# A change to a kernel

A Trainium2 kernel in raw Bass. Each change is traced through the code before it is run; then its result is given, and at the end why.

## The inputs

From the reference program:

~~~python
kernel_name = 'mk_seq_postln_d1_jaxref_r8_62df2b'
~~~

The reference program's inputs, by name, type and shape:

~~~text
L0_attn_x: float32 [2, 2048, 128]
L0_attn_Wq: float32 [4, 128, 128]
L0_attn_bq: float32 [4, 128]
L0_attn_Wk: float32 [4, 128, 128]
L0_attn_bk: float32 [4, 128]
L0_attn_Wv: float32 [4, 128, 128]
L0_attn_bv: float32 [4, 128]
L0_attn_Wo: float32 [4, 128, 128]
L0_attn_bo: float32 [4, 128]
L0_attn_ln1_s: float32 [4, 128]
L0_attn_ln1_b: float32 [4, 128]
L0_attn_W1: float32 [4, 128, 512]
L0_attn_b1: float32 [4, 512]
L0_attn_W2: float32 [4, 512, 128]
L0_attn_b2: float32 [4, 128]
L0_attn_ln2_s: float32 [4, 128]
L0_attn_ln2_b: float32 [4, 128]
L0_ffn_W_fc: float32 [512, 128]
L0_ffn_ln_w: float32 [512]
L0_ffn_ln_b: float32 [512]
L0_ffn_W_proj: float32 [128, 512]
~~~

## The kernel

This version passes the check below. Parts that the changes do not touch are left out, as marked.

~~~python
from contextlib import ExitStack
import concourse.bass as bass
from concourse import mybir
P = 128
LAYERS = 4
BATCHES = 2
SEQ = 2048
TOKENS = BATCHES * SEQ
BANK = 512
PAIR = 2 * BANK
PAIRS = TOKENS // PAIR
PAIRS_PER_BATCH = PAIRS // BATCHES
FF = 512
FT = FF // P
ROW = 128
ROWS_PER_PAIR = PAIR // ROW
ROWS = PAIRS_PER_BATCH * ROWS_PER_PAIR
STEPS = LAYERS * BATCHES
LOW = 32
ZEPS = 1e-6
BLOCK_EPS = 1e-6
OUTER_EPS = 1e-5
F32 = mybir.dt.float32
F32R = mybir.dt.float32r
I32 = mybir.dt.int32
ALU = mybir.AluOpType
ACT = mybir.ActivationFunctionType
AX = mybir.AxisListType
WQ, WK, WV, WO, W1, W2 = 0, P, 2 * P, 3 * P, 4 * P, 4 * P + FF
PAR = W2 + FF
BQ, BK, BV, BO, LN1S, LN1B = range(6)
B2, LN2S, LN2B = range(3)
NATT, NOUT = 6, 3
LAYER_COLS = PAR + NATT + NOUT + FT
QKV = 3 * P
RSQRT_STEPS = 9
FOLD_STEPS = 7
RING = 4
ORDER = [("k", 0), ("v", 0), ("q", 0), ("k", 1), ("v", 1), ("q", 1), ("f", 0), ("fold", 0), ("o", 0), ("o", 1),
         ("f", 1), ("c1", 0), ("c2", 0), ("c1", 1), None, ("v1", 0), ("v1", 1), ("r1", 0),
         None, ("r1", 1), ("h", 0, 0), None, ("h", 0, 1), None, ("h", 0, 2), ("h", 0, 3), ("c2", 1), ("r2", 0),
         ("h", 1, 0), ("v2", 1), ("h", 1, 1), ("h", 1, 2), ("h", 1, 3), None, None, ("r2", 1)]
assert len(ORDER) % RING == 0
OF_STEP_BEFORE = ("f", "c2", "v2", "r2")
HIDDEN = [[("h", p, j) for j in range(FT)] for p in range(PAIRS)]
TURNS = [("f2", 2), ("f2+", 2), ("cx", 0), ("cx", 1), ("f2", 3), ("f2+", 3), ("vx", 0), ("c2", 2), ("c2", 3),
         ("rx", 0), ("rx", 1), ("v2", 1)] + HIDDEN[0] + HIDDEN[1]
TURNS += [("r2", 2), ("r2", 3), ("f", 0), ("f+", 0), ("cx", 2), ("cx", 3), ("g", 0), ("vx", 1), ("g", 1), ("f", 1),
          ("rx", 2), ("rx", 3), ("f+", 1), ("rf", 0)] + HIDDEN[2]
TURNS += [("rf", 1)] + HIDDEN[3] + [("cz", 0), ("g", 2), ("f", 2), ("f+", 2), ("rf", 2), ("g", 3), ("f", 3), ("f+", 3)]
TURNS += [("rf", 3), ("cz", 1), ("vz", 0), ("cz", 2), ("cz", 3), ("rz", 0), ("rz", 1), ("vz", 1), ("rz", 2), ("rz", 3)]
LAST = [key for key in TURNS if key[0][-1] != "+"]
def build(nc, x_in, layers_in, fc_in, proj_in, ffn_ln_in, out):
    with ExitStack() as ctx:
        def sb(name, shape, dt=F32):
            return ctx.enter_context(nc.sbuf_tensor(name, shape, dt))
        def sem(name):
            return ctx.enter_context(nc.semaphore(name))
        x = sb("x", [P, TOKENS])
        xh = sb("xh", [P, TOKENS], F32R)
        xl = sb("xl", [P, TOKENS], F32R)
        y = sb("y", [P, TOKENS])
        s = y
        yc = sb("yc", [P, TOKENS])
        h = sb("h", [P, 2, FT * PAIR])
        sq1 = sb("sq1", [P, 2, PAIR])
        sq2 = sb("sq2", [P, 2, PAIR])
        a1 = sb("a1", [P, 2, PAIR])
        a2 = sb("a2", [P, 2, PAIR])
        kw = sb("kw", [P, 2, PAIR])
        qw = sb("qw", [P, 2, PAIR])
        kk = sb("kk", [P, 2, PAIR])
        raw = sb("raw", [P, LAYER_COLS])
        wh = sb("wh", [P, QKV + FF], F32R)
        wl = sb("wl", [P, QKV + FF], F32R)
        w2 = sb("w2", [P, FF])
        wo = sb("wo", [P, P])
        wo_kv = sb("wo_kv", [P, P])
        att = sb("att", [P, NATT])
        outp = sb("outp", [P, NOUT])
        b1 = sb("b1", [P, FT])
        minus_b = sb("minus_b", [P, 2])
        b_plus = sb("b_plus", [P, 2])
        ksum = sb("ksum", [P, PAIRS_PER_BATCH])
        kvsum = sb("kvsum", [P, PAIRS_PER_BATCH])
        fold = sb("fold", [P, FOLD_STEPS])
        bias_o = sb("bias_o", [P, 1])
        vv = sb("vv", [ROWS, ROW])
        tf = sb("tf", [ROWS, ROW])
        ry = sb("ry", [ROWS, ROW])
        mu = sb("mu", [ROWS, ROW])
        rr1 = sb("rr1", [LOW + ROWS, ROW], F32R)
        rr2 = sb("rr2", [LOW + ROWS_PER_PAIR, 2, ROW], F32R)
        rr3 = sb("rr3", [LOW + ROWS, ROW], F32R)
        center = sb("center", [P, P], F32R)
        slide = sb("slide", [P, 2 * ROWS - 1])
        slide_ff = sb("slide_ff", [P, 2 * ROWS - 1])
        ones = sb("ones", [P, P])
        ones_ff = sb("ones_ff", [P, P])
        pick = sb("pick", [LOW + ROWS, ROWS, P], F32R)
        fc = sq2[:, 0, 0:FF]
        proj = sq2[:, 0, FF:2 * FF]
        tern = sq2[:, 1, 0:FF]
        ffn_norm = sb("ffn_norm", [P, 2 * FT])
        tfc = sb("tfc", [P, FF], F32R)
        pw = sb("pw", [P, FF])
        gam = sb("gam", [P, 2, 4])
        cb = sb("cb", [P, 1])
        tile = [ctx.enter_context(nc.psum_tensor(f"tile{n}", [P, PAIR], F32)) for n in range(RING)]
        att_in, w_in, ffn_in, stored = (sem(n) for n in ("att_in", "w_in", "ffn_in", "stored"))
        x_loaded = [sem(f"x_loaded_{p}") for p in range(PAIRS)]
        x_again = [sem(f"x_again_{n}") for n in range(BATCHES)]
        const_ready, zero_ready, g_part = (sem(n) for n in ("const_ready", "zero_ready", "g_part"))
        k_mm, v_mm, q_mm, fold_mm, o_mm, h_mm, f_mm, gam_mm, cb_mm, pw_mm, rf_mm, g_mm = (
            sem(n) for n in ("k_mm", "v_mm", "q_mm", "fold_mm", "o_mm", "h_mm", "f_mm", "gam_mm", "cb_mm", "pw_mm",
                             "rf_mm", "g_mm"))
        k_neg, k_exp, q_exp, s_ln, s_ready, o_once, o_ready, f_ready, h_ready, g_sq, p_out = (
            sem(n) for n in ("k_neg", "k_exp", "q_exp", "s_ln", "s_ready", "o_once", "o_ready", "f_ready", "h_ready",
                             "g_sq", "p_out"))
        att_ready, w_hi, w_lo, w1_hi, w1_lo, w2_ready, b_ready = (
            sem(n) for n in ("att_ready", "w_hi", "w_lo", "w1_hi", "w1_lo", "w2_ready", "b_ready"))
        k_round, k_ready, kv_ready, q_neg, q_round, q_max, folded, bias_ready = (
            sem(n) for n in ("k_round", "k_ready", "kv_ready", "q_neg", "q_round", "q_max", "folded", "bias_ready"))
        tern_step, gam_step, s_sum, moment, y_step = (
            sem(n) for n in ("tern_step", "gam_step", "s_sum", "moment", "y_step"))
# ... lines 126 to 131 left out
        def cols(n, p):
            return slice(n * SEQ + p * PAIR, n * SEQ + (p + 1) * PAIR)
        def bank_cols(n, p, at, width):
            return slice(n * SEQ + p * PAIR + at, n * SEQ + p * PAIR + at + width)
        def ge(eng, sem, value):
            if not isinstance(value, int) or value > 0:
                eng.wait_ge(sem, value)
        def slot_of(key):
            return ORDER.index(key) % RING
        def last_slot_of(key):
            return LAST.index(key) % RING
        def reader(t, key):
            kind, p = key[0], key[1]
            of_t = 2 * t + p + 1
            of_b = 2 * (t - 1) + p + 1
            return {
                "k": (k_ready, of_t), "v": (kv_ready, of_t), "q": (q_max, of_t), "o": (o_once, of_t),
                "fold": (bias_ready, t + 1), "h": (h_ready, 2 * FT * t + p * FT + key[-1] + 1),
                "c1": (yc_ready["1"], of_t), "v1": (rsqrt["1"], (of_t - 1) * RSQRT_STEPS + 1),
                "r1": (x_norm["1"], 3 * t + 2 + p), "f": (f_ready, of_b), "c2": (yc_ready["2"], of_b),
                "v2": (rsqrt["2"], (t - 1) * RSQRT_STEPS + 1), "r2": (x_norm["2"], of_b),
            }[kind]
        def last_reader(key):
            kind, p = key[0], key[1]
            if kind == "h":
                return h_ready, 2 * FT * STEPS + p * FT + key[-1] + 1
            if kind[0] in "cvr" and kind[1] in "2xz":
                k = kind[1]
                first = 2 * STEPS - PAIRS if k == "2" else 0
                calls = STEPS - 1 if k == "2" else p
                return {"c": (yc_ready[k], first + p + 1), "v": (rsqrt[k], calls * RSQRT_STEPS + 1),
                        "r": (x_norm[k], first + p + 1)}[kind[0]]
            return {"f2": (f_ready, 2 * STEPS - PAIRS + p + 1), "f": (p_out, p + 1), "rf": (y_step, p + 1),
                    "g": (moment, 3 * p + 2)}[kind]
        block = ctx.enter_context(nc.Block())
        @block.sync
        def _(sp):
            def load_x(p):
                sp.dma_start(x[:, p * PAIR:(p + 1) * PAIR], x_in[:, p * PAIR:(p + 1) * PAIR]).then_inc(x_loaded[p], 16)
            sp.dma_start(raw[:, 0:W1], layers_in[0][:, 0:W1]).then_inc(att_in, 16)
            sp.dma_start(raw[:, PAR:], layers_in[0][:, PAR:]).then_inc(att_in, 16)
# ... lines 173 to 186 left out
            for p in range(PAIRS):
                sp.wait_ge(x_norm["z"], p + 1)
                sp.dma_start(out[:, p * PAIR:(p + 1) * PAIR], x[:, p * PAIR:(p + 1) * PAIR]).then_inc(stored, 16)
            sp.wait_ge(stored, 16 * PAIRS)
        @block.gpsimd
        def _(pool):
# ... lines 193 to 219 left out
            def low_sums(n, done):
                for p in range(PAIRS_PER_BATCH):
                    c = cols(n, p)
                    pool.wait_ge(y_hi["2"], done + p + 1)
                    pool.tensor_tensor(xl[:, c], y[:, c], xh[:, c].bitcast(F32), ALU.subtract).then_inc(y_lo["2"], 1)
            def low_parts(n, t):
                low_sums(n, 2 * (t - 1))
                for p in range(PAIRS_PER_BATCH):
                    pool.wait_ge(x_new["2"], 2 * (t - 1) + p + 1)
                    pool.tensor_tensor(xl[:, cols(n, p)], x[:, cols(n, p)], xh[:, cols(n, p)].bitcast(F32),
                                       ALU.subtract).then_inc(x_lo["2"], 1)
            with pool.Fori(0, LAYERS - 1) as i:
                low_parts(0, 2 * i + 1)
                low_parts(1, 2 * i + 2)
            low_sums(0, 2 * (STEPS - 2))
            low_sums(1, 2 * (STEPS - 1))
            for p in range(PAIRS):
                pool.wait_ge(h_ready, 2 * FT * STEPS + p * FT + 2)
                if p >= 2:
                    pool.wait_ge(g_mm, 2 * (p - 1))
                pool.tensor_tensor(kw[:, p % 2, :], h[:, p % 2, 0:PAIR], h[:, p % 2, PAIR:2 * PAIR],
                                   ALU.add).then_inc(g_part, 1)
                for j in range(2, FT):
                    pool.wait_ge(h_ready, 2 * FT * STEPS + p * FT + j + 1)
                    pool.wait_ge(g_part, p * (FT - 1) + j - 1)
                    pool.tensor_tensor(kw[:, p % 2, :], kw[:, p % 2, :], h[:, p % 2, j * PAIR:(j + 1) * PAIR],
                                       ALU.add).then_inc(g_part, 1)
        @block.scalar
        def _(act):
            def squares(k, slot, n, p, done, reuse=None):
                act.wait_ge(c_mm[k], done + 1)
                if reuse is not None:
                    act.wait_ge(var_mm[k], reuse)
                act.activation(squares_of[k][:, p, :], tile[slot][:, :], ACT.Square).then_inc(sq_ready[k], 1)
                act.activation(yc[:, cols(n, p)], tile[slot][:, :], ACT.Copy).then_inc(yc_ready[k], 1)
            def step(t, n, layer, attend=True, left=True):
                def exps(p):
                    m = 2 * t + p
                    act.wait_ge(k_mm, m + 1)
                    act.activation(kw[:, p, :], tile[slot_of(("k", p))][:, :], ACT.Relu, bias=minus_b[:, 1:2],
                                   scale=-1.0).then_inc(k_neg, 1)
                    act.wait_ge(k_neg, m + 1)
                    act.activation(kw[:, p, :], kw[:, p, :], ACT.Exp, scale=-1.0).then_inc(k_exp, 1)
                    act.wait_ge(q_mm, m + 1)
                    act.activation(qw[:, p, :], tile[slot_of(("q", p))][:, :], ACT.Relu, bias=minus_b[:, 0:1],
                                   scale=-1.0).then_inc(q_neg, 1)
                    act.wait_ge(q_neg, m + 1)
                    act.activation(qw[:, p, :], qw[:, p, :], ACT.Exp, scale=-1.0).then_inc(q_exp, 1)
                def shares(p):
                    act.wait_ge(folded, t * FOLD_STEPS + 3)
                    act.wait_ge(q_max, 2 * t + p + 1)
                    act.activation(s[:, cols(n, p)], s[:, cols(n, p)], ACT.Ln, bias=1.0,
                                   scale=fold[:, 2:3]).then_inc(s_ln, 1)
                def shares_out(p):
                    act.wait_ge(s_ln, 2 * t + p + 1)
                    act.activation(s[:, cols(n, p)], s[:, cols(n, p)], ACT.Exp, scale=-1.0).then_inc(s_ready, 1)
                if attend:
                    act.preload_act_table_set("natural_log_exp_and_others")
                    act.wait_ge(b_ready, 2 * (layer + 1))
                    exps(0)
                    exps(1)
                    shares(0)
                    shares_out(0)
                    shares(1)
                    shares_out(1)
                def fed(p):
                    act.wait_ge(f_mm, 2 * (t - 1) + p + 1)
                    act.activation(a2[:, p, :], tile[slot_of(("f", p))][:, :], ACT.Gelu_apprx_tanh,
                                   bias=outp[:, B2:B2 + 1]).then_inc(f_ready, 1)
                def up(p, js):
                    for j in js:
                        act.wait_ge(h_mm, 2 * FT * t + p * FT + j + 1)
                        act.activation(h[:, p, j * PAIR:(j + 1) * PAIR], tile[slot_of(("h", p, j))][:, :],
                                       ACT.Gelu_apprx_tanh, bias=b1[:, j:j + 1]).then_inc(h_ready, 1)
                if left:
                    fed(0)
                if attend:
                    act.wait_ge(bias_ready, t + 1)
                    for p in range(2):
                        act.wait_ge(o_mm, 2 * t + p + 1)
                        act.activation(a1[:, p, :], tile[slot_of(("o", p))][:, :], ACT.Gelu_apprx_tanh,
                                       bias=bias_o[:, 0:1]).then_inc(o_once, 1)
                        act.wait_ge(o_once, 2 * t + p + 1)
                        act.activation(a1[:, p, :], a1[:, p, :], ACT.Gelu_apprx_tanh).then_inc(o_ready, 1)
                squares("1", slot_of(("c1", 0)), n, 0, 2 * t)
                if left:
                    squares("2", slot_of(("c2", 0)), 1 - n, 0, 2 * (t - 1))
                squares("1", slot_of(("c1", 1)), n, 1, 2 * t + 1)
                def first_high(p, at, width, turn):
                    c = bank_cols(n, p, at, width)
                    act.wait_ge(x_norm["1"], 3 * t + turn + 1)
                    act.activation(xh[:, c], yc[:, c], ACT.Identity, bias=att[:, LN1B:LN1B + 1]).then_inc(x_hi["1"], 1)
                if left:
                    fed(1)
                if attend:
                    first_high(0, 0, BANK, 0)
                    first_high(0, BANK, BANK, 1)
                    first_high(1, 0, PAIR, 2)
                    up(0, range(FT))
                if left:
                    squares("2", slot_of(("c2", 1)), 1 - n, 1, 2 * (t - 1) + 1)
                if attend:
                    up(1, range(FT))
            step(0, 0, 0, left=False)
            with act.Fori(0, LAYERS - 1) as i:
                step(2 * i + 1, 1, i)
                step(2 * i + 2, 0, i + 1)
            step(STEPS - 1, 1, LAYERS - 1)
            def last_fed(p):
                m = 2 * STEPS - PAIRS + p
                act.wait_ge(f_mm, m + 1)
                act.activation(a2[:, p % 2, :], tile[last_slot_of(("f2", p))][:, :], ACT.Gelu_apprx_tanh,
                               bias=outp[:, B2:B2 + 1]).then_inc(f_ready, 1)
            def last_squares(k, p):
                first = 2 * STEPS - PAIRS if k == "2" else 0
                squares(k, last_slot_of((f"c{k}", p)), p // 2, p % 2, first + p, 1 if k != "2" and p >= 2 else None)
            def last_hidden(p):
                q = p % 2
                for j in range(FT):
                    act.wait_ge(h_mm, 2 * FT * STEPS + p * FT + j + 1)
                    if p >= 2 and j == 0:
                        act.wait_ge(f_mm, 2 * STEPS + p - 1)
                        act.wait_ge(g_part, (p - 1) * (FT - 1))
                    act.activation(h[:, q, j * PAIR:(j + 1) * PAIR], tile[last_slot_of(("h", p, j))][:, :],
                                   ACT.Gelu).then_inc(h_ready, 1)
            def hidden_squares(p):
                q = p % 2
                if p >= 2:
                    act.wait_ge(s_sum, (p - 1) * (FT - 1))
                    act.wait_ge(g_mm, 2 * (p - 1))
                for j, square in enumerate((a1, qw, kk, a2)):
                    act.wait_ge(h_ready, 2 * FT * STEPS + p * FT + j + 1)
                    act.activation(square[:, q, :], h[:, q, j * PAIR:(j + 1) * PAIR], ACT.Square).then_inc(g_sq, 1)
            def projected(p):
                act.wait_ge(f_mm, 2 * STEPS + p + 1)
                act.activation(yc[:, cols(p // 2, p % 2)], tile[last_slot_of(("f", p))][:, :], ACT.Copy).then_inc(p_out, 1)
            last_fed(2)
            last_squares("x", 0)
            last_squares("x", 1)
            last_fed(3)
            last_squares("2", 2)
            last_squares("2", 3)
            last_hidden(0)
            last_hidden(1)
            hidden_squares(0)
            hidden_squares(1)
            projected(0)
            last_squares("x", 2)
            last_squares("x", 3)
            projected(1)
            last_hidden(2)
            hidden_squares(2)
            last_hidden(3)
            hidden_squares(3)
            last_squares("z", 0)
            projected(2)
            projected(3)
            last_squares("z", 1)
            last_squares("z", 2)
            last_squares("z", 3)
        @block.vector
        def _(dve):
            def rsqrt_of(k, call, src, rows, high, low, eps, variance=None):
                base = call * RSQRT_STEPS
                v, f, r = (z[0:rows, :] for z in (vv, tf, ry))
                if variance is None:
                    dve.tensor_scalar(v, src, eps, None, ALU.add).then_inc(rsqrt[k], 1)
                else:
                    variance(rsqrt[k])
                dve.wait_ge(rsqrt[k], base + 1)
                dve.tensor_scalar(r.bitcast(I32), v.bitcast(I32), -0.5, float(0x5F3759DF), ALU.mult,
                                  ALU.add).then_inc(rsqrt[k], 1)
                dve.wait_ge(rsqrt[k], base + 2)
                dve.tensor_tensor(f, r, r, ALU.mult).then_inc(rsqrt[k], 1)
                dve.wait_ge(rsqrt[k], base + 3)
                dve.scalar_tensor_tensor(f, f, -0.5, v, ALU.mult, ALU.mult).then_inc(rsqrt[k], 1)
                dve.wait_ge(rsqrt[k], base + 4)
                dve.scalar_tensor_tensor(r, f, 1.5, r, ALU.add, ALU.mult).then_inc(rsqrt[k], 1)
                dve.wait_ge(rsqrt[k], base + 5)
# ... lines 399 to 409 left out
            def normed(k, c, rstd, pairs, done, scale, shift=None, parts=None):
                dve.wait_ge(r_mm[k], pairs)
                dve.wait_ge(yc_ready[k], pairs)
                dve.scalar_tensor_tensor(x[:, c], yc[:, c], scale, rstd, ALU.mult, ALU.mult).then_inc(x_norm[k], 1)
                dve.wait_ge(x_norm[k], done + 1)
                if parts is not None:
                    dve.tensor_scalar(xh[:, c], x[:, c], 0.0 if shift is None else shift, None, ALU.add).then_inc(x_hi[k], 1)
                    dve.wait_ge(x_hi[k], parts + 1)
                if shift is not None:
                    dve.tensor_scalar(x[:, c], x[:, c], shift, None, ALU.add).then_inc(x_new[k], 1)
            def split_sum(n, p, done):
                dve.wait_ge(y_ready["2"], done + 1)
                dve.tensor_copy(xh[:, cols(n, p)], y[:, cols(n, p)]).then_inc(y_hi["2"], 1)
            def split_low(k, c):
                dve.tensor_tensor(xl[:, c], x[:, c], xh[:, c].bitcast(F32), ALU.subtract).then_inc(x_lo[k], 1)
# ... lines 425 to 438 left out
            def take_up(layer):
                dve.wait_ge(w_in, 16 * (layer + 1))
                dve.tensor_copy(wh[:, QKV:], raw[:, W1:W1 + FF]).then_inc(w1_hi, 1)
                dve.wait_ge(w1_hi, layer + 1)
                dve.tensor_tensor(wl[:, QKV:], raw[:, W1:W1 + FF], wh[:, QKV:].bitcast(F32), ALU.subtract).then_inc(w1_lo, 1)
                dve.tensor_copy(b1[:, :], raw[:, PAR + NATT + NOUT:LAYER_COLS]).then_inc(w1_lo, 1)
            def take_down(layer):
                dve.tensor_copy(w2[:, :], raw[:, W2:W2 + FF]).then_inc(w2_ready, 1)
                dve.tensor_copy(outp[:, :], raw[:, PAR + NATT:PAR + NATT + NOUT]).then_inc(w2_ready, 1)
                dve.wait_ge(w2_ready, 2 * (layer + 1))
            def weight_means():
                dve.wait_ge(ffn_in, 48)
                for n, w in enumerate((fc, proj)):
                    dve.tensor_reduce(gam[:, n, 0:1], w, AX.X, ALU.add, apply_absolute_value=True).then_inc(gam_step, 1)
            def ternary():
                dve.wait_ge(gam_mm, 1)
                sums_of_w = tile[slot_of(("c2", 0))]
                for n, (w, z) in enumerate(((fc, tfc), (proj, pw))):
                    base = 5 * n
# ... lines 458 to 467 left out
            def scaled_projection():
                dve.wait_ge(cb_mm, 1)
                dve.tensor_copy(cb[:, :], tile[slot_of(("f", 1))][:, 0:1]).then_inc(gam_step, 1)
                for j in range(FT):
                    dve.tensor_scalar(pw[:, j * P:(j + 1) * P], pw[:, j * P:(j + 1) * P], ffn_norm[:, j:j + 1], None,
                                      ALU.mult).then_inc(gam_step, 1)
                dve.wait_ge(gam_step, 3 + FT)
            def centered_projection():
                dve.wait_ge(pw_mm, 1)
                for j in range(FT):
                    dve.tensor_tensor(pw[:, j * P:(j + 1) * P], pw[:, j * P:(j + 1) * P], tile[slot_of(("v2", 1))][:, 0:P],
                                      ALU.subtract).then_inc(gam_step, 1)
            def step(t, n, layer, attend=True, left=True, next_layer=None, last=False):
                def keys(p):
                    m = 2 * t + p
                    k_tile, v_tile = (tile[slot_of((z, p))] for z in "kv")
                    dve.wait_ge(k_exp, m + 1)
                    dve.tensor_scalar(kw[:, p, :], kw[:, p, :], -1.0, 1.0, ALU.add, ALU.add).then_inc(k_round, 1)
                    dve.wait_ge(k_round, m + 1)
                    dve.scalar_tensor_tensor(kk[:, p, :], k_tile[:, :], b_plus[:, 1:2], kw[:, p, :], ALU.add,
                                             ALU.max, accum_out=ksum[:, p:p + 1]).then_inc(k_ready, 1)
                    dve.wait_ge(k_ready, m + 1)
                    dve.wait_ge(v_mm, m + 1)
                    dve.scalar_tensor_tensor(kk[:, p, :], v_tile[:, :], att[:, BV:BV + 1], kk[:, p, :], ALU.add,
                                             ALU.mult, accum_out=kvsum[:, p:p + 1]).then_inc(kv_ready, 1)
                def queries(p):
                    m = 2 * t + p
                    q_tile = tile[slot_of(("q", p))]
                    dve.wait_ge(q_exp, m + 1)
                    dve.tensor_scalar(qw[:, p, :], qw[:, p, :], -1.0, 1.0, ALU.add, ALU.add).then_inc(q_round, 1)
                    dve.wait_ge(q_round, m + 1)
                    dve.scalar_tensor_tensor(s[:, cols(n, p)], q_tile[:, :], b_plus[:, 0:1], qw[:, p, :], ALU.add,
                                             ALU.max).then_inc(q_max, 1)
                def fold_kv():
                    base = t * FOLD_STEPS
                    col = [fold[:, c:c + 1] for c in range(FOLD_STEPS)]
                    dve.wait_ge(kv_ready, 2 * t + 2)
                    dve.tensor_tensor(col[0], ksum[:, 0:1], ksum[:, 1:2], ALU.add).then_inc(folded, 1)
                    dve.tensor_tensor(col[1], kvsum[:, 0:1], kvsum[:, 1:2], ALU.add).then_inc(folded, 1)
                    dve.wait_ge(folded, base + 2)
                    dve.tensor_scalar(col[2], col[0], 1.0 / ZEPS, None, ALU.mult).then_inc(folded, 1)
                    dve.tensor_scalar(col[3], col[0], 2.0 ** -30, None, ALU.max).then_inc(folded, 1)
                    dve.wait_ge(folded, base + 4)
                    dve.reciprocal(col[4], col[3]).then_inc(folded, 1)
                    dve.wait_ge(folded, base + 5)
                    dve.tensor_tensor(col[5], col[1], col[4], ALU.mult).then_inc(folded, 1)
                    dve.wait_ge(folded, base + 6)
                    dve.tensor_scalar(wo_kv[:, :], wo[:, :], col[5], -1.0, ALU.mult, ALU.mult).then_inc(folded, 1)
                def constant_part():
                    dve.wait_ge(fold_mm, t + 1)
                    dve.tensor_tensor(bias_o[:, :], tile[slot_of(("fold", 0))][:, 0:1], att[:, BO:BO + 1],
                                      ALU.add).then_inc(bias_ready, 1)
                b = 1 - n
                if attend:
                    keys(0)
                    queries(0)
                    keys(1)
                    fold_kv()
                    queries(1)
                    constant_part()
                    if n == 0:
                        take_up(layer)
                def second_sum(p):
                    dve.wait_ge(f_ready, 2 * (t - 1) + p + 1)
                    dve.tensor_tensor(y[:, cols(b, p)], a2[:, p, :], x[:, cols(b, p)], ALU.add).then_inc(y_ready["2"], 1)
                    split_sum(b, p, 2 * (t - 1) + p)
                def second_rsqrt():
                    dve.wait_ge(var_mm["2"], t)
                    rsqrt_of("2", t - 1, tile[slot_of(("v2", 1))][0:ROWS_PER_PAIR, 0:ROW], ROWS_PER_PAIR,
                             rr2[0:ROWS_PER_PAIR, 1, :], rr2[LOW:LOW + ROWS_PER_PAIR, 1, :], BLOCK_EPS)
                def second_norm(p):
                    m = 2 * (t - 1) + p
                    normed("2", cols(b, p), tile[slot_of(("r2", p))][:, :], m + 1, m, outp[:, LN2S:LN2S + 1],
                           outp[:, LN2B:LN2B + 1], None if last else PAIRS + m)
                def first_scaled(p, at, width):
                    c = bank_cols(n, p, at, width)
                    dve.wait_ge(r_mm["1"], 2 * t + p + 1)
                    dve.wait_ge(yc_ready["1"], 2 * t + p + 1)
                    dve.scalar_tensor_tensor(yc[:, c], yc[:, c], att[:, LN1S:LN1S + 1], tile[slot_of(("r1", p))][:, at:at + width],
                                             ALU.mult, ALU.mult).then_inc(x_norm["1"], 1)
                def first_shifted(p, at, width, turn):
                    c = bank_cols(n, p, at, width)
                    dve.wait_ge(x_norm["1"], 3 * t + turn + 1)
                    dve.tensor_scalar(x[:, c], yc[:, c], att[:, LN1B:LN1B + 1], None, ALU.add).then_inc(x_new["1"], 1)
                def first_low(p, at, width, turn):
                    dve.wait_ge(x_new["1"], 3 * t + turn + 1)
                    dve.wait_ge(x_hi["1"], 3 * t + turn + 1)
                    split_low("1", bank_cols(n, p, at, width))
                if not left:
                    weight_means()
                if left:
                    second_sum(0)
                if attend:
                    for p in range(2):
                        dve.wait_ge(o_ready, 2 * t + p + 1)
                        dve.tensor_tensor(y[:, cols(n, p)], a1[:, p, :], x[:, cols(n, p)], ALU.add).then_inc(y_ready["1"], 1)
                if not left:
                    ternary()
                    scaled_projection()
                if attend:
                    for p, rows, rr in ((0, ROWS_PER_PAIR, rr2[:, 0, :]), (1, ROWS, rr1)):
                        dve.wait_ge(var_mm["1"], 2 * t + p + 1)
                        rsqrt_of("1", 2 * t + p, tile[slot_of(("v1", p))][0:rows, 0:ROW], rows, rr[0:rows, :],
                                 rr[LOW:LOW + rows, :], BLOCK_EPS)
                    first_scaled(0, 0, BANK)
                    first_shifted(0, 0, BANK, 0)
                    first_scaled(0, BANK, BANK)
                    first_low(0, 0, BANK, 0)
                    first_shifted(0, BANK, BANK, 1)
                    first_low(0, BANK, BANK, 1)
                    first_scaled(1, 0, PAIR)
                if left:
                    second_sum(1)
                if attend:
                    first_shifted(1, 0, PAIR, 2)
                    first_low(1, 0, PAIR, 2)
                if left:
                    second_norm(0)
                    if attend and n == 1 and next_layer is not None:
                        take_attention(next_layer)
                    second_rsqrt()
                    second_norm(1)
                else:
                    centered_projection()
                if attend and n == 0:
                    if left:
                        dve.wait_ge(x_new["2"], 2 * t)
                    take_down(layer)
            take_attention(0)
            for p in range(PAIRS_PER_BATCH):
                dve.wait_ge(x_loaded[p], 16)
                dve.tensor_copy(xh[:, cols(0, p)], x[:, cols(0, p)]).then_inc(x_hi["2"], 1)
                dve.wait_ge(x_hi["2"], p + 1)
                split_low("2", cols(0, p))
            step(0, 0, 0, left=False)
            with dve.Fori(0, LAYERS - 1) as i:
                step(2 * i + 1, 1, i, next_layer=i + 1)
                step(2 * i + 2, 0, i + 1)
            step(STEPS - 1, 1, LAYERS - 1, last=True)
            def last_sum(p):
                c = cols(p // 2, p % 2)
                dve.wait_ge(f_ready, 2 * STEPS - PAIRS + p + 1)
                dve.tensor_tensor(y[:, c], a2[:, p % 2, :], x[:, c], ALU.add).then_inc(y_ready["2"], 1)
                split_sum(p // 2, p % 2, 2 * STEPS - PAIRS + p)
            def outer_sum(p):
                c = cols(p // 2, p % 2)
                if p % 2 == 0:
                    dve.wait_ge(x_again[p // 2], 16)
                dve.wait_ge(x_new["2"], 2 * STEPS - PAIRS + p + 1)
                dve.tensor_tensor(y[:, c], y[:, c], x[:, c], ALU.add).then_inc(y_ready["x"], 1)
            def rsqrt_rows(k, b, call, eps):
                dve.wait_ge(var_mm[k], call + 1)
                rr = (rr1, rr3)[b]
                rsqrt_of(k, call, tile[last_slot_of((f"v{k}", b))][0:ROWS, 0:ROW], ROWS, rr[0:ROWS, :],
                         rr[LOW:LOW + ROWS, :], eps)
            def last_second(p):
                m = 2 * STEPS - PAIRS + p
                normed("2", cols(p // 2, p % 2), tile[last_slot_of(("r2", p))][:, :], m + 1, m, outp[:, LN2S:LN2S + 1],
                       outp[:, LN2B:LN2B + 1])
            def outer(p):
                c = cols(p // 2, p % 2)
                normed("x", c, tile[last_slot_of(("rx", p))][:, :], p + 1, p, 1.0, parts=p)
                split_low("x", c)
            def last_norm(p):
                normed("z", cols(p // 2, p % 2), tile[last_slot_of(("rz", p))][:, :], p + 1, p, 1.0)
            def square_sum(p):
                for j, square in enumerate((qw, kk, a2)):
                    m = p * (FT - 1) + j
                    dve.wait_ge(g_sq, p * FT + j + 2)
                    if j > 0:
                        dve.wait_ge(s_sum, m)
                    dve.tensor_tensor(a1[:, p % 2, :], a1[:, p % 2, :], square[:, p % 2, :], ALU.add).then_inc(s_sum, 1)
            def hidden_rsqrt(p):
                dve.wait_ge(g_mm, 2 * (p + 1))
                g = tile[last_slot_of(("g", p))][0:ROWS_PER_PAIR, :]
                m, v = mu[0:ROWS_PER_PAIR, :], vv[0:ROWS_PER_PAIR, :]
                def variance(done):
                    dve.tensor_copy(m, g[:, 0:ROW]).then_inc(moment, 1)
                    dve.tensor_scalar(v, g[:, BANK:BANK + ROW], OUTER_EPS, None, ALU.add).then_inc(moment, 1)
                    dve.wait_ge(moment, 3 * p + 2)
                    dve.tensor_tensor(m, m, m, ALU.mult).then_inc(moment, 1)
                    dve.wait_ge(moment, 3 * p + 3)
                    dve.tensor_tensor(v, v, m, ALU.subtract).then_inc(done, 1)
                rsqrt_of("g", p, None, ROWS_PER_PAIR, rr2[0:ROWS_PER_PAIR, p % 2, :],
                         rr2[LOW:LOW + ROWS_PER_PAIR, p % 2, :], OUTER_EPS, variance)
            def fed_forward(p):
                c = cols(p // 2, p % 2)
                dve.wait_ge(rf_mm, p + 1)
                dve.wait_ge(p_out, p + 1)
                dve.tensor_tensor(yc[:, c], yc[:, c], tile[last_slot_of(("rf", p))][:, :], ALU.mult).then_inc(y_step, 1)
                dve.wait_ge(y_step, p + 1)
                dve.scalar_tensor_tensor(y[:, c], yc[:, c], cb[:, 0:1], x[:, c], ALU.add, ALU.add).then_inc(y_ready["z"], 1)
            outer_sum(0)
            outer_sum(1)
            last_sum(2)
# ... lines 663 to 693 left out
        def _(pe):
            def halves(slot):
                return [(tile[slot][:, c * BANK:(c + 1) * BANK], c * BANK) for c in range(PAIR // BANK)]
            def part(n, p, at):
                return slice(n * SEQ + p * PAIR + at, n * SEQ + p * PAIR + at + BANK)
            def centered(k, slot, n, p, ready):
                for dst, at in halves(slot):
                    c = part(n, p, at)
                    if k != "2":
                        pe.wait_ge(y_ready[k], ready)
                        mm = pe.matmul(dst, center[:, :].bitcast(F32), y[:, c], start=True, stop=True)
                        continue
                    pe.wait_ge(y_hi[k], ready)
                    pe.matmul(dst, center[:, :], xh[:, c], start=True, stop=False)
                    pe.wait_ge(y_lo[k], ready)
                    mm = pe.matmul(dst, center[:, :], xl[:, c], start=False, stop=True)
                mm.then_inc(c_mm[k], 1)
            def mean_rows(dst, weights, rows, src, row0, first, last):
                for r in range(ROWS_PER_PAIR):
                    at = ROWS - 1 - row0 - r
                    mm = pe.matmul(dst, weights[:, at:at + rows], src[:, r * ROW:(r + 1) * ROW],
                                   start=first and r == 0, stop=last and r == ROWS_PER_PAIR - 1)
                return mm
            def spread(slot, rr, rows, row0):
                for r in range(ROWS_PER_PAIR):
                    mm = pe.matmul(tile[slot][:, r * ROW:(r + 1) * ROW], pick[0:LOW + rows, row0 + r, :], rr,
                                   start=True, stop=True)
                return mm
            def weight_sums(slot):
                pe.wait_ge(const_ready, 9)
                pe.wait_ge(gam_step, 2)
                for n in range(2):
                    mm = pe.matmul(tile[slot][:, n:n + 1], ones[:, :], gam[:, n, 0:1], start=True, stop=True)
                mm.then_inc(gam_mm, 1)
            def projected_ln_b(slot):
                pe.wait_ge(tern_step, 10)
                for j in range(FT):
                    mm = pe.matmul(tile[slot][:, 0:1], pw[:, j * P:(j + 1) * P], ffn_norm[:, FT + j:FT + j + 1],
                                   start=(j == 0), stop=(j == FT - 1))
                mm.then_inc(cb_mm, 1)
            def projection_means(slot):
                pe.wait_ge(gam_step, 3 + FT)
                for j in range(FT):
                    mm = pe.matmul(tile[slot][:, 0:P], ones_ff[:, :], pw[:, j * P:(j + 1) * P], start=(j == 0),
                                   stop=(j == FT - 1))
                mm.then_inc(pw_mm, 1)
            def step(t, n, layer, attend=True, left=True):
                def absent(key):
                    return key is None or not (left if key[0] in OF_STEP_BEFORE else attend)
                def free(key):
                    at = ORDER.index(key) - RING
                    while absent(ORDER[at]) if at >= 0 else ORDER[at] is None:
                        at -= RING
                    earlier = ORDER[at]
                    if at < 0 and earlier[0] == "r2":
                        pe.wait_ge(x_hi["2"], 2 * t + earlier[1] + 1)
                    elif at < 0 and earlier[0] == "v2":
                        pass
                    elif at < 0:
# ... lines 753 to 756 left out
                def product(slots, w0s, p, done, hi, lo):
                    for half in range(PAIR // BANK):
                        for slot, w0 in zip(slots, w0s):
                            dst, at = halves(slot)[half]
# ... lines 761 to 771 left out
                def qkv(p):
                    for name, w0, done in (("k", WK, k_mm), ("v", WV, v_mm), ("q", WQ, q_mm)):
                        product([free((name, p))], [w0], p, done, lambda half: (x_hi["2"], 2 * t + p + 1),
                                lambda half: (x_lo["2"], 2 * t + p + 1))
                def up(p, js):
                    pe.wait_ge(w1_lo, 2 * layer + 2)
                    product([free(("h", p, j)) for j in js], [QKV + j * P for j in js], p, h_mm,
                            lambda half: (x_hi["1"], 3 * t + (half + 1 if p == 0 else 3)),
                            lambda half: (x_lo["1"], 3 * t + (half + 1 if p == 0 else 3)))
                def down(p, half):
                    if half == 0:
                        free(("f", p))
                        pe.wait_ge(h_ready, 2 * FT * (t - 1) + (p + 1) * FT)
                    dst, at = halves(slot_of(("f", p)))[half]
                    for j in range(FT):
                        mm = pe.matmul(dst, w2[:, j * P:(j + 1) * P], h[:, p, j * PAIR + at:j * PAIR + at + BANK],
                                       start=(j == 0), stop=(j == FT - 1))
                    if half == 1:
                        mm.then_inc(f_mm, 1)
                def attention_out():
                    slot = free(("fold", 0))
                    pe.wait_ge(folded, (t + 1) * FOLD_STEPS)
                    pe.matmul(tile[slot][:, 0:1], wo[:, :], fold[:, 5:6], start=True, stop=True).then_inc(fold_mm, 1)
                    for p in range(2):
                        slot = free(("o", p))
                        pe.wait_ge(s_ready, 2 * t + p + 1)
                        for dst, at in halves(slot):
                            mm = pe.matmul(dst, wo_kv[:, :], s[:, part(n, p, at)], start=True, stop=True)
                        mm.then_inc(o_mm, 1)
                def first_variance(p):
                    slot = free(("v1", p))
                    joint = p == 1 and left
                    rows = ROWS if p == 1 else ROWS_PER_PAIR
                    dst = tile[slot][0:rows, 0:ROW]
                    if joint:
                        pe.wait_ge(sq_ready["2"], 2 * (t - 1) + 1)
                        mean_rows(dst, slide, rows, sq2[:, 0, :], ROWS_PER_PAIR, True, False)
                    pe.wait_ge(sq_ready["1"], 2 * t + p + 1)
                    mean_rows(dst, slide, rows, sq1[:, p, :], 0, not joint, True).then_inc(var_mm["1"], 1)
                def second_variance():
                    slot = free(("v2", 1))
                    pe.wait_ge(sq_ready["2"], 2 * (t - 1) + 2)
                    mean_rows(tile[slot][0:ROWS_PER_PAIR, 0:ROW], slide, ROWS_PER_PAIR, sq2[:, 1, :], 0,
                              True, True).then_inc(var_mm["2"], 1)
                def first_rstd(p):
                    slot = free(("r1", p))
                    pe.wait_ge(r_ready["1"], 2 * (2 * t + p + 1))
                    if p == 0:
                        mm = spread(slot, rr2[:, 0, :], ROWS_PER_PAIR, 0)
                    else:
                        mm = spread(slot, rr1[:, :], ROWS, 0)
                    mm.then_inc(r_mm["1"], 1)
                def second_rstd(p):
                    slot = free(("r2", p))
                    if p == 0:
                        pe.wait_ge(r_ready["1"], 4 * (t + 1))
                        mm = spread(slot, rr1[:, :], ROWS, ROWS_PER_PAIR)
                    else:
                        pe.wait_ge(r_ready["2"], 2 * t)
                        mm = spread(slot, rr2[:, 1, :], ROWS_PER_PAIR, 0)
                    mm.then_inc(r_mm["2"], 1)
                def first_centered(p):
                    centered("1", free(("c1", p)), n, p, 2 * t + p + 1)
                def second_centered(p):
                    centered("2", free(("c2", p)), 1 - n, p, 2 * (t - 1) + p + 1)
                if attend:
                    pe.wait_ge(w_lo, layer + 1)
                    qkv(0)
                    qkv(1)
                if left:
                    pe.wait_ge(w2_ready, 2 * (layer if attend and n == 0 else layer + 1) if attend else 2 * LAYERS)
                    down(0, 0)
                    down(0, 1)
                if attend:
                    attention_out()
                if left:
                    down(1, 0)
                else:
                    weight_sums(free(("c2", 0)))
                first_centered(0)
                if left:
                    second_centered(0)
                first_centered(1)
                if not left:
                    projected_ln_b(free(("f", 1)))
                first_variance(0)
                first_variance(1)
                first_rstd(0)
                if left:
                    down(1, 1)
                if attend:
                    first_rstd(1)
                    up(0, [0, 1])
                    up(0, [2])
                    up(0, [3])
                if left:
                    second_centered(1)
                    second_rstd(0)
                if attend:
                    up(1, [0])
                if left:
                    second_variance()
                else:
                    projection_means(free(("v2", 1)))
                if attend:
                    up(1, [1])
                    up(1, [2])
                    up(1, [3])
                if left:
                    second_rstd(1)
            step(0, 0, 0, left=False)
            pe.wait_ge(gam_step, 3 + 2 * FT)
            with pe.Fori(0, LAYERS - 1) as i:
                step(2 * i + 1, 1, i)
                step(2 * i + 2, 0, i + 1)
            step(STEPS - 1, 1, LAYERS - 1)
            def last(key):
                kind, p = key[0], key[1]
                n, q = p // 2, p % 2
                if kind in ("f", "f+", "f2", "f2+"):
                    half = int(kind[-1] == "+")
                    name, weights, ready = ("f2", w2, 2 * FT * (STEPS - 1) + (q + 1) * FT) if kind[:2] == "f2" else (
                        "f", pw, 2 * FT * STEPS + (p + 1) * FT)
                    slot = last_slot_of((name, p))
                    if half == 0:
                        freed(slot, (name, p))
                        pe.wait_ge(h_ready, ready)
                    dst, at = halves(slot)[half]
                    for j in range(FT):
                        mm = pe.matmul(dst, weights[:, j * P:(j + 1) * P], h[:, q, j * PAIR + at:j * PAIR + at + BANK],
                                       start=(j == 0), stop=(j == FT - 1))
                    if half == 1:
                        mm.then_inc(f_mm, 1)
                    return
                slot = last_slot_of(key)
                freed(slot, key)
                if kind == "h":
                    j = key[2]
                    for dst, at in halves(slot):
                        c = part(n, q, at)
                        pe.wait_ge(x_hi["x"], p + 1)
                        pe.matmul(dst, tfc[:, j * P:(j + 1) * P], xh[:, c], start=True, stop=False)
                        pe.wait_ge(x_lo["x"], p + 1)
                        mm = pe.matmul(dst, tfc[:, j * P:(j + 1) * P], xl[:, c], start=False, stop=True)
                    mm.then_inc(h_mm, 1)
                elif kind == "g":
                    pe.wait_ge(g_part, (p + 1) * (FT - 1))
                    pe.wait_ge(s_sum, (p + 1) * (FT - 1))
                    for bank, src in enumerate((kw, a1)):
                        mean_rows(tile[slot][0:ROWS_PER_PAIR, bank * BANK:bank * BANK + ROW], slide_ff, ROWS_PER_PAIR,
                                  src[:, q, :], 0, True, True).then_inc(g_mm, 1)
                elif kind == "rf":
                    pe.wait_ge(r_ready["g"], 2 * (p + 1))
                    spread(slot, rr2[:, q, :], ROWS_PER_PAIR, 0).then_inc(rf_mm, 1)
                else:
                    k = kind[1]
                    first = 2 * STEPS - PAIRS if k == "2" else 0
                    if kind[0] == "c":
                        centered(k, slot, n, q, first + p + 1)
                    elif kind[0] == "v":
                        for q in range(2):
                            pe.wait_ge(sq_ready[k], first + 2 * p + q + 1)
                            mm = mean_rows(tile[slot][0:ROWS, 0:ROW], slide, ROWS, squares_of[k][:, q, :],
                                           q * ROWS_PER_PAIR, q == 0, q == 1)
                        mm.then_inc(var_mm[k], 1)
                    else:
                        pe.wait_ge(r_ready[k], 2 * (STEPS if k == "2" else n + 1))
                        spread(slot, (rr1, rr3)[n][:, :], ROWS, q * ROWS_PER_PAIR).then_inc(r_mm[k], 1)
            def freed(slot, key):
                at = LAST.index(key) - RING
                if at >= 0:
                    pe.wait_ge(*last_reader(LAST[at]))
                    return
                while ORDER[at] is None:
                    at -= RING
                pe.wait_ge(*reader(STEPS - 1, ORDER[at]))
            for key in TURNS:
                last(key)
def kernel(**inputs):
# ... lines 951 to 969 left out
    args = [nc.dram_tensor(n, v.shape, mybir.dt.from_np(v.dtype), kind="ExternalInput").ap() for n, v in arrays.items()]
    out = nc.dram_tensor("out_t", (P, TOKENS), F32, kind="ExternalOutput").ap()
# ... lines 972 to 975 left out
~~~

## The check

Each version is built for the chip and then run in the instruction-level simulator with its race detector on. The run must end, and the outputs must be finite and agree with the reference within bounds. A version can fail by a data race, a semaphore race, a deadlock, NaN or inf, wrong values, a read of memory that it has not written, or a refusal by the build. The simulator fills memory that was never written with NaN and refuses most reads of bytes that still belong to an earlier tile. The race detector takes semaphore waits and drains, with what follows from them, as order. Queue order serves between TensorE's matmuls and transposes, except in the row-tile case below; on another engine it does not order a compute instruction's write after an earlier compute instruction's read, whatever the distance. It also counts as data races, when nothing orders them, two engines on one PSUM bank and 32-partition quadrant, reads included; two matmuls from different row tiles of one tiling mode into one bank and quadrant; and two Pool instructions in which different Q7 cores both read or both write the same 16 partitions, the cores being counted from each operand's start partition. A wait on an engine's compute instruction covers its earlier compute instructions. Most reads of SBUF or PSUM bytes last written under another tensor's name are refused, padding included.

## Change 1, to the kernel above

~~~diff
--- before.py
+++ after.py
@@ -38,8 +38,8 @@
 RING = 4
 ORDER = [("k", 0), ("v", 0), ("q", 0), ("k", 1), ("v", 1), ("q", 1), ("f", 0), ("fold", 0), ("o", 0), ("o", 1),
          ("f", 1), ("c1", 0), ("c2", 0), ("c1", 1), None, ("v1", 0), ("v1", 1), ("r1", 0),
-         None, ("r1", 1), ("h", 0, 0), None, ("h", 0, 1), None, ("h", 0, 2), ("h", 0, 3), ("c2", 1), ("r2", 0),
-         ("h", 1, 0), ("v2", 1), ("h", 1, 1), ("h", 1, 2), ("h", 1, 3), None, None, ("r2", 1)]
+         None, ("h", 0, 0), ("h", 0, 1), None, ("r1", 1), ("h", 0, 2), ("h", 0, 3), ("c2", 1), ("r2", 0),
+         ("h", 1, 0), ("v2", 1), ("h", 1, 1), ("h", 1, 2), None, None, ("h", 1, 3), None, ("r2", 1)]
 assert len(ORDER) % RING == 0
 OF_STEP_BEFORE = ("f", "c2", "v2", "r2")
 HIDDEN = [[("h", p, j) for j in range(FT)] for p in range(PAIRS)]
@@ -309,13 +309,15 @@
                     c = bank_cols(n, p, at, width)
                     act.wait_ge(x_norm["1"], 3 * t + turn + 1)
                     act.activation(xh[:, c], yc[:, c], ACT.Identity, bias=att[:, LN1B:LN1B + 1]).then_inc(x_hi["1"], 1)
+                if attend:
+                    first_high(0, 0, BANK, 0)
                 if left:
                     fed(1)
                 if attend:
-                    first_high(0, 0, BANK, 0)
                     first_high(0, BANK, BANK, 1)
+                    up(0, [0, 1])
                     first_high(1, 0, PAIR, 2)
-                    up(0, range(FT))
+                    up(0, [2, 3])
                 if left:
                     squares("2", slot_of(("c2", 1)), 1 - n, 1, 2 * (t - 1) + 1)
                 if attend:
@@ -575,10 +577,10 @@
                     first_low(0, 0, BANK, 0)
                     first_shifted(0, BANK, BANK, 1)
                     first_low(0, BANK, BANK, 1)
+                if left:
+                    second_sum(1)
+                if attend:
                     first_scaled(1, 0, PAIR)
-                if left:
-                    second_sum(1)
-                if attend:
                     first_shifted(1, 0, PAIR, 2)
                     first_low(1, 0, PAIR, 2)
                 if left:
@@ -860,8 +862,8 @@
                 if left:
                     down(1, 1)
                 if attend:
+                    up(0, [0, 1])
                     first_rstd(1)
-                    up(0, [0, 1])
                     up(0, [2])
                     up(0, [3])
                 if left:
~~~

### Trace

1. The hunks, in order.
   - ORDER: `("r1", 1)` moves behind `("h", 0, 1)`, and later keys and Nones shift. This touches the PSUM slots, `free`, `freed` and every `slot_of`.
   - ACT: `first_high(0, 0, BANK, 0)` goes before `fed(1)`. `up(0, ...)` is split around `first_high(1, ...)`.
   - DVE: `second_sum(1)` goes before `first_scaled(1, 0, PAIR)`.
   - PE: `up(0, [0, 1])` goes before `first_rstd(1)`.

2. New positions (slots): v1,0 15 (3); v1,1 16 (0); r1,0 17 (1); h00 19 (3); h01 20 (0); r1,1 22 (2); h02 23 (3); h03 24 (0); c2,1 25 (1); r2,0 26 (2); h10 27 (3); v2,1 28 (0); h11 29 (1); h12 30 (2); h13 33 (1); r2,1 35 (3). There are still 36 entries, so the assert holds. PE issues these tiles in that sequence, so position minus 4 names the previous user.

3. Waits inside a step with `left`.
   - h00 waits for v1,0 and h01 for v1,1, each by the first increment of its rsqrt call, which is the tile read.
   - r1,1 goes 18 None, 14 None, 10 f1, and waits for `f_ready` 2(t-1)+2.
   - h02 follows h00, h03 follows h01, and c2,1 follows r1,0 (`x_norm["1"]` 3t+2, both halves read).
   - r2,0 follows r1,1 (3t+3), h10 follows h02, and v2,1 follows h03.
   - h11 follows c2,1, h12 follows r2,0, h13 follows h11, and r2,1 follows h10.

   Each wait covers the tile's reader.

4. Step 0: can r1,1 overwrite the `projected_ln_b` sum in slot 2? There f1 counts as absent, so `free` falls back to q0. The copy into `cb` runs in `scaled_projection`, ahead of both rsqrt calls on DVE. `first_rstd(1)` waits `r_ready["1"]` at 4, which comes out of the second call, so the copy is covered.

5. Step 0, slot 0: `projection_means` waits for h03, and DVE reads `slot_of(("v2", 1))`, the same slot. Nothing else in the step takes slot 0 afterwards. `pe.wait_ge(gam_step, 3 + 2 * FT)` stands before the loop and covers `centered_projection`.

6. Step boundary: k0 now finds -4 None, then -8 v2,1, where the code says `pass`. Is k0 unguarded? PE has already passed `second_rstd(1)`, which waits `r_ready["2"]` 2t, produced after the v2 tile was read. After step 0 the `gam_step` wait serves instead. v0 finds h13 and q0 finds h12; the wait lines for those kinds are partly left out, and the kinds were handled there before. k1 finds r2,1 and waits `x_hi["2"]`. For t=1, r2,1 never existed and slot 3 last held h10. The ordinary h13 wait of v0, earlier on PE, covers h10 because ACT reads in sequence.

7. Final phase: f2,2 (slot 0) waits for v2,1, `rsqrt["2"]` 6*9+1 = 55. cx,0 waits for h13, cx,1 for h12, and f2,3 for r2,1. All name the latest users.

8. Is there a cycle? With t=1, PE h00/h01 need `x_hi["1"]` and `x_lo["1"]` 4, then 5. DVE produces `x_norm` 4 and 5 from r1,0 alone. `first_low` turn 1 needs ACT's second high part, behind `fed(1)`, which needs `down(1, 1)`; PE issues that before h00. `second_sum(1)` then has `f_ready` 2. r1,1 needs `r_ready` 8, already produced, and the same f_ready. DVE scales pair 1 (`x_norm` 6), and ACT reaches `first_high` turn 2 after h00 and h01, which need nothing from r1,1. PE c2,1 needs `y_hi` of pair 1, issued earlier on DVE. h12 needs `x_norm["2"]` 1 from r2,0, issued before it. For the last attended step, t=7, the same chain holds with `x_norm` 22, 23, 24. No cycle appears.

9. SBUF reuse. `up(0, [0, 1])` overwrites `h[:, 0]` after `h_mm`, and PE ran `down(0, *)` earlier. The Trainium skill (TensorE) says matmuls complete in program order, so that read is finished. Moved `second_sum(1)` overwrites y and xh of batch b, pair 1; their earlier PE reads precede `f_mm`, behind `f_ready`. rr1 is read by r1,1 and r2,0 before the next step's rsqrt of it. `first_high` still waits for its own `x_norm`, and the earlier qkv reads of xh precede the r1 matmuls.

10. PSUM banks: slot 2 passes from ACT (f1) to PE to DVE (r1,1), each by a wait; slots 3 and 0 go from DVE (v1) to PE to ACT the same way. Semaphores keep one incrementing engine and per-step counts 3 (`x_norm["1"]`) and 8 (`h_ready`).

11. Forecast: no fault found. The riskiest new access is k0 writing slot 0 after v2,1 under the `pass` branch; `pe.wait_ge(r_ready["2"], 2 * t)` closes it. A small doubt remains over the unseen lines of `free` and `take_attention`.

Verdict before the run: it passes the check (chance of passing: 88 in 100).

### Result

The version passed the check.

## Why change 1 passed

A near version failed with a data race:

~~~text
PsumBankConflict: PSUM bank conflict (core 0): DVE READ(tile0) and the earlier PE WRITE(tile0) both use PSUM bank 0, partitions 0-31, and nothing orders them: the earlier instruction is PE instruction #132 and engine DVE is only synchronized with PE instructions through #117.
Prior Instruction I-2159 :  PE Matmult wait:S[x_lo_1]>=3 out=[dt.float32@tile0_set:[[1024, 128], [1, 512]]] in=[dt.float32r@xl_set+1024:[[4096, 128], [1, 512]], dt.float32r@wh_set+768:[[896, 128], [1, 128]]] start_tensor_calc=False stop_tensor_calc=True tile_size=(128, 128) tile_position=(0, 0) 
[cut]
~~~

From that version to this one:

~~~diff
--- before.py
+++ after.py
@@ -40,5 +40,5 @@
          ("f", 1), ("c1", 0), ("c2", 0), ("c1", 1), None, ("v1", 0), ("v1", 1), ("r1", 0),
          None, ("h", 0, 0), ("h", 0, 1), None, ("r1", 1), ("h", 0, 2), ("h", 0, 3), ("c2", 1), ("r2", 0),
-         ("h", 1, 0), ("v2", 1), ("h", 1, 1), ("h", 1, 2), None, ("h", 1, 3), None, None, ("r2", 1)]
+         ("h", 1, 0), ("v2", 1), ("h", 1, 1), ("h", 1, 2), None, None, ("h", 1, 3), None, ("r2", 1)]
 assert len(ORDER) % RING == 0
 OF_STEP_BEFORE = ("f", "c2", "v2", "r2")
@@ -578,8 +578,8 @@
                     first_shifted(0, BANK, BANK, 1)
                     first_low(0, BANK, BANK, 1)
+                if left:
+                    second_sum(1)
+                if attend:
                     first_scaled(1, 0, PAIR)
-                if left:
-                    second_sum(1)
-                if attend:
                     first_shifted(1, 0, PAIR, 2)
                     first_low(1, 0, PAIR, 2)
~~~

The easiest break was slot 0 in step 0. There `left=False`, so PE runs `projection_means(free(("v2", 1)))`. `v2` has position 28 and slot 0, and DVE reads that tile in `centered_projection` after `pw_mm`.

The near ORDER put `("h", 1, 3)` at position 32, also slot 0. In step 0, `v2` counts as absent in `free`, so the search goes back to `("h", 0, 3)` and PE gets no wait on DVE's reads.

The message fits exactly: `wait:S[x_lo_1]>=3` is t=0, `xl_set+1024` is pair 1, and `wh_set+768` is 384 + 3·128, so j=3. It is the first half of that hidden tile, in bank 0 of `tile0`. The DVE read of `tile0` is most likely the `ALU.subtract` of `centered_projection`; its line is not printed.

The passing line is `("h", 1, 2), None, None, ("h", 1, 3), None, ("r2", 1)]`. `("h", 1, 3)` is at 33, slot 1, behind `("h", 1, 1)`. The next slot 0 writer is k0 of step 1, behind `pe.wait_ge(gam_step, 3 + 2 * FT)`: 2 + 1 + 4 + 4 = 11 increments, the last four after the tile reads. The rule against unordered engines on one bank and quadrant stands in the message, and the Trainium skill's PSUM page agrees.

On a chip. No chip run of this version is shown, and a pass in the simulator leaves that open.

The trace in hindsight. The forecast was right. Step 5 decided it: it names the DVE read of slot 0, finds no later user in the step, and cites the `gam_step` wait. Step 11 ranked k0 under `pass` as riskiest and named `r_ready["2"]`; for k0 of step 1 only the `gam_step` wait serves, as step 6 says.

Step 10, "Semaphores keep one incrementing engine", is false as worded: `x_lo["2"]` is raised by DVE's `split_low("2", ...)` before step 0 and by Pool's `low_parts` later; the change does not touch it. The slots, fallbacks and counts of steps 2 to 9 recount correctly. Step 6 rested partly on left-out lines of `free` for the `h` kinds; the pass settles that doubt for the simulator, as it does step 8's absence of a cycle.

To carry over. When a slot order list is reshuffled, recompute slots also for the special step whose entries count as absent but whose slots are borrowed. Check that the next writer of each borrowed slot waits for the borrower's reader.
